# A change to a kernel

A Trainium2 kernel in raw Bass. Each change is traced through the code before it is run; then its result is given, and at the end why.

## The inputs

From the reference program:

~~~python
kernel_name = 'mk_seq_postln_d2_jaxref_r8_1ad02a'
~~~

The reference program's inputs, by name, type and shape:

~~~text
L0_attn_x: float32 [4, 512, 256]
L0_attn_Wq: float32 [256, 256]
L0_attn_Wk: float32 [256, 256]
L0_attn_Wv: float32 [256, 256]
L0_attn_Wo: float32 [256, 256]
L0_attn_Wb: float32 [256, 16]
L0_ffn_amp_w: float32 [256, 256]
L0_ffn_amp_b: float32 [256]
L0_ffn_ph_w: float32 [256, 256]
L0_ffn_ph_b: float32 [256]
L0_ffn_ent_w: float32 [2, 256, 1024]
L0_ffn_ent_b: float32 [2, 1024]
L0_ffn_ent_pw: float32 [2, 1024, 256]
L0_ffn_ent_pb: float32 [2, 256]
L0_ffn_path_w: float32 [2, 2, 256, 256]
L0_ffn_path_b: float32 [2, 2, 256]
L0_ffn_phase: float32 [2, 2, 256]
L0_ffn_ln3_g: float32 [2, 256]
L0_ffn_ln3_b: float32 [2, 256]
L0_ffn_ln4_g: float32 [2, 256]
L0_ffn_ln4_b: float32 [2, 256]
L1_attn_c_attn_w: float32 [288, 256]
L1_attn_c_attn_b: float32 [288]
L1_attn_c_proj_w: float32 [256, 256]
L1_attn_c_proj_b: float32 [256]
L1_ffn_Wg: float32 [256, 8]
L1_ffn_W: float32 [8, 256, 256]
L1_ffn_b: float32 [8, 256]
~~~

## The kernel

This version passes the check below. Parts that the changes do not touch are left out, as marked.

~~~python
import itertools
from contextlib import ExitStack
import numpy as np
import concourse.bass as bass
from concourse import mybir
ALU = mybir.AluOpType
ACT = mybir.ActivationFunctionType
AX = mybir.AxisListType
F32 = mybir.dt.float32
BF16 = mybir.dt.bfloat16
I32 = mybir.dt.int32
P = 128
B, N, D, H = 4, 512, 256, 16
HD = D // H
KD = D // P
R = 32
NT = N // R
G4 = 4
NG = NT // G4
# ... lines 20 to 25 left out
E = 8
# ... lines 27 to 32 left out
    def sem(name):
        held.append(nc.alloc_semaphore(prefix + name))
        return held[-1]
    return sem
def bcast(ap, dims):
    return bass.AP(tensor=ap.tensor, offset=ap.offset, ap=[list(ap.ap[0])] + [list(d) for d in dims])
def rows_bcast(dram, offset, n):
    return bass.AP(tensor=dram.tensor, offset=dram.offset + offset, ap=[[0, P], [1, n]])
# ... lines 41 to 53 left out
def heads_stored(eng, g, i):
    eng.wait_ge(g.q_st[i], 16 * NG // 2)
    eng.wait_ge(g.k_st[i], 16 * 4 * NG // 2)
def phase_qkv(nc, g):
    with ExitStack() as ctx:
        sb = lambda n, s, d=F32: ctx.enter_context(nc.sbuf_tensor(n, s, d))
        sem = semaphores(nc, ctx, "")
# ... lines 61 to 63 left out
        xT = sb("l0_xT", [P, G4, KD, P])
# ... lines 65 to 71 left out
        ld_x, ld_w, ld_i, ld_c = [sem(f"x_loaded{q}") for q in range(NG)], sem("w_loaded"), sem("identity_loaded"), sem("rope_loaded")
# ... lines 73 to 78 left out
        ps = g.ps
# ... lines 80 to 86 left out
        def _(sp):
# ... lines 88 to 90 left out
            sp.dma_start(g.idf[:, :], g.ident_d).then_inc(ld_i, 16)
# ... lines 92 to 98 left out
            for q in range(NG):
                if q == LAST:
                    sp.wait_ge(beta_ok, 2 * NG)
# ... lines 102 to 108 left out
        def _(act):
# ... lines 110 to 112 left out
            def transposed(c):
# ... lines 114 to 116 left out
                nc.scalar.copy(xT[:, c % G4, :, :], ps[:, c % 2, 0:KD * P].rearrange("p (k m) -> p k m", k=KD)).then_inc(xT_sb, 1)
            def rows(c):
# ... lines 119 to 121 left out
                nc.scalar.copy(qk[:, c % 8, :], ps[:, 2 + c % 2, :]).then_inc(qk_sb, 1)
            def k_operands(c):
                q, o = c // G4, c % G4 * R
                act.wait_ge(kT_ps, c + 1)
                nc.scalar.copy(g.KT[:, :, c, :], ps[:, 6, :].rearrange("p (g m) -> p g m", g=HG)).then_inc(kk_sb, 1)
                if q >= 2 and c % G4 == 0:
                    act.wait_ge(g.k_st[q % 2], 16 * 4 * (q // 2))
                nc.scalar.copy(QKT[q % 2][:, 4:8, :, o:o + R], ps[:, 6, :].rearrange("p (x b i) -> p x b i", x=4, b=B)).then_inc(kk_sb, 1)
            def exp(q):
                be = g.beta[:, q * G4:(q + 1) * G4, :]
                act.wait_ge(v_sb, (q + 1) * G4)
                nc.scalar.activation(be, be, ACT.Exp, scale=-1.0).then_inc(bexp, 1)
# ... lines 134 to 137 left out
            def k_rows(q):
                act.wait_ge(kn_ok, q + 1)
                nc.scalar.copy(g.VK[:, q * G4:(q + 1) * G4, :, HD:2 * HD], g.KBP[:, q * G4:(q + 1) * G4, :, 0:HD]).then_inc(kr_ok, 1)
# ... lines 141 to 155 left out
            act.wait_ge(kk_sb, 2 * G4 * NG)
# ... lines 157 to 166 left out
        def key_rows(eng, engine, q):
# ... lines 168 to 171 left out
            engine.tensor_tensor(g.KBP[:, gs, :, 0:HD], kv, bcast(ss[:, :, :], [[H, G4], [1, H], [0, HD]]), ALU.mult).then_inc(kn_ok, 1)
            eng.wait_ge(kn_ok, q + 1)
            eng.wait_ge(beta_ok, 2 * q + 2)
            engine.tensor_tensor(g.KBP[:, gs, :, HD:2 * HD], g.KBP[:, gs, :, 0:HD], bcast(g.beta[:, gs, :], [[H, G4], [1, H], [0, HD]]), ALU.mult).then_inc(kb_ok, 1)
        @block.vector
        def _(dve):
# ... lines 178 to 205 left out
            def beta_steps(q):
                be = g.beta[:, q * G4:(q + 1) * G4, :]
                dve.wait_ge(bexp, q + 1)
                nc.vector.tensor_scalar(be, be, 0.5, 0.5, ALU.mult, ALU.add).then_inc(beta_ok, 1)
                dve.wait_ge(beta_ok, 2 * q + 1)
                nc.vector.reciprocal(be, be).then_inc(beta_ok, 1)
            def keys(q):
# ... lines 213 to 217 left out
                nc.vector.reciprocal(ss[:, :, :], ss[:, :, :]).then_inc(rs_ok, 1)
# ... lines 219 to 311 left out
    ps = g.ps
# ... lines 313 to 315 left out
        sb = lambda n, s, d=F32: both.enter_context(nc.sbuf_tensor(n, s, d))
# ... lines 317 to 326 left out
def delta_blocks(nc, g, ps, UW, VC, IS, eye, own):
    with ExitStack() as ctx:
        sb = lambda n, s, d=F32: ctx.enter_context(nc.sbuf_tensor(n, s, d))
        sem = semaphores(nc, ctx, "")
# ... lines 331 to 385 left out
        def _(pe):
# ... lines 387 to 404 left out
            def columns():
                pe.wait_ge(g.early_ld, 16 * len(VECS))
                nc.tensor.transpose(bank("cols")[:, 0:NVEC], g.vec_rows[0:NVEC, :], g.idf[0:NVEC, 0:NVEC]).then_inc(e_ps, 1)
# ... lines 408 to 415 left out
            def ent_products(l):
                pe.wait_ge(e_ok, E_AT[f"T{l}_3"] + 1)
                for m in range(KD):
# ... lines 419 to 421 left out
                    nc.tensor.matmul(o[:, m * P:(m + 1) * P], g.idf[:, :], g.idf[:, :], start=False, stop=True).then_inc(e_ps, 1)
# ... lines 423 to 451 left out
        def _(dve):
# ... lines 453 to 459 left out
            for x in range(2):
                dve.wait_ge(l_ok[x], 16 * 2 * B)
                for j in range(0, CH, 4):
                    lj = L[:, x, j:j + 4, :, j + 1:]
                    nc.vector.tensor_tensor(lj, lj, bcast(bl[:, j:j + 4, H2 * x:H2 * x + H2], [[H, 4], [1, H2], [0, CH - 1 - j]]), ALU.mult).then_inc(la_ok, 1)
# ... lines 465 to 483 left out
        def _(act):
            for u in range(2 * NP):
# ... lines 486 to 488 left out
                for b in range(2, B):
                    diagonal(nc.scalar.copy, u, b).then_inc(at_ok[1], 1)
            def taken(step, dst, n):
                act.wait_ge(e_ps, E_AT[step] + 1)
                nc.scalar.copy(dst, e_bank(step)[:, 0:n]).then_inc(e_ok, 1)
# ... lines 494 to 508 left out
            for u in range(NP):
                act.wait_ge(uw_ps, u + 1)
                uw_rows(nc.scalar.copy, u).then_inc(uw_ok[1], 1)
# ... lines 512 to 515 left out
            for u in range(NP + 1, 2 * NP, 2):
                act.wait_ge(uw_ps, u + 1)
                uw_rows(nc.scalar.copy, u).then_inc(uw_ok[1], 1)
# ... lines 519 to 521 left out
        def _(pool):
# ... lines 523 to 537 left out
            for f in range(2):
                nc.gpsimd.tensor_copy(IS[:, f, :, :, :].rearrange("p q b e -> p (q b) e"), bcast(eye[:, :], [[0, 2 * B], [1, HD]])).then_inc(start_ok, 1)
# ... lines 540 to 571 left out
def delta_scan(nc, g, ps, UW, VA, VC, IS, eye, own, NV, NB2, OT):
    with ExitStack() as ctx:
        sem = semaphores(nc, ctx, "")
        mask_ld, ones_ok = sem("mask_loaded"), sem("ones_rows")
        g.maskq = g.forever.enter_context(nc.sbuf_tensor("mask_q_rows", [P, N], F32, side="right"))
        g.QS, g.KS = (g.ring.enter_context(nc.sbuf_tensor(n, [P, g.NS, HG, N], F32, side="right")) for n in ("q_heads", "kb_heads"))
# ... lines 578 to 580 left out
        side = lambda n, s, d=F32: g.ring.enter_context(nc.sbuf_tensor(f"l0_{n}", s, d, side="right"))
# ... lines 582 to 589 left out
        def _(pe):
            def ent_product(m, k):
                o = ent_psum(f"W1_{m}")
                nc.tensor.matmul(o[:, 0:D], g.ewT1[:, k, m * P:(m + 1) * P], g.epw[1][:, k, :], start=(k == 0), stop=False)
                if k == KF - 1:
                    nc.tensor.matmul(o[:, m * P:(m + 1) * P], g.idf[:, :], g.idf[:, :], start=False, stop=True).then_inc(g.e_ps, 1)
# ... lines 596 to 632 left out
        def _(dve):
# ... lines 634 to 639 left out
            for s in range(NB2):
# ... lines 641 to 643 left out
                for f in range(2):
# ... lines 645 to 647 left out
                    nc.vector.tensor_tensor(VA[:, s % NV, f, :, :, :, :].rearrange("p j q b e -> p j q (b e)"), ps[:, 4 * f:4 * f + 4, 0:2 * WB].rearrange("p j (q n) -> p j q n", q=2),
                                            bcast(own[:, s % 2, :], [[0, 4], [0, 2], [1, WB]]), ALU.mult).then_inc(vn_ok[f], 1)
# ... lines 650 to 652 left out
        def _(act):
            for m in range(KD):
                act.wait_ge(g.e_ps, E_AT[f"W1_{m}"] + 1)
                nc.scalar.copy(g.Wf2[:, 1, m, :], ent_psum(f"W1_{m}")[:, 0:D]).then_inc(g.e_ok, 1)
# ... lines 657 to 742 left out
        sb = lambda n, s, d=F32: ctx.enter_context(nc.sbuf_tensor(f"{name}_{n}", s, d))
# ... lines 744 to 758 left out
class Attention:
    def __init__(self, nc, g, ctx, name, OT, QT, KT, streamed, max_row, va, PT, QM, sb):
        sem = semaphores(nc, ctx, f"{name}_")
# ... lines 762 to 765 left out
        self.zero_ok, self.row_ps, self.row_ok = sem("max_rows_zeroed"), sem("score_rows_psum"), sem("score_rows_read")
# ... lines 767 to 778 left out
    def tensor(self, pe, beside_first_rows, rows_stored=None):
        def scoresT(G, u, i, part):
            b, gq, j = G // HG, G % HG, 2 * (u % 2) + i
            if part == 0:
                if SCORE_AT[G, u, i] >= 4:
                    pe.wait_ge(self.x_ok, SCORE_AT[G, u, i] - 3)
                if u == SCORE_ORDER[0] and i == 0:
                    pe.wait_ge(self.row_ok, ROW_AT[G, UNITS, 0] + 1)
# ... lines 787 to 793 left out
        def rows(G, u, i, part):
            b, gq, j = G // HG, G % HG, 2 * (u % 2) + i
            if part == 0:
                if ROW_AT[G, u, i] >= 4:
                    pe.wait_ge(self.row_ok, ROW_AT[G, u, i] - 3)
# ... lines 799 to 806 left out
        def maxT(G):
            pe.wait_ge(self.row_ok, max(ROW_AT[G, UNITS, 0] - 3, ROW_AT[G, ROW_SEQ[-1], 1] + 1))
# ... lines 809 to 826 left out
        def step(S, row):
            for part in range(2):
                for i in range(2):
                    for G, u in S:
                        if part < len(KEYS[u // 2]):
                            scoresT(G, u, i, part)
                    for G, u in row:
                        if part < len(ROWS[u]):
                            rows(G, u, i, part)
# ... lines 836 to 850 left out
    def vector(self, dve):
        dve.wait_ge(self.zero_ok, 1)
        for n, (G, u, i) in enumerate(ROW_AT):
            b, gq = G // HG, G % HG
            dve.wait_ge(self.row_ps, n + 1)
            if u < UNITS:
                c = SLOT * (2 * (u % 2) + i) + self.max_row
                for t, o in ROWS[u]:
                    w = (t + 1) * P
                    last = self.nc.vector.tensor_tensor_reduce(out=self.junk[:, n % 4, o:o + w], in0=self.g.ps[:, self.row_bank(G, u, i), o:o + w], in1=self.g.maskq[:, N - w:N], scale=-1.0,
                                                          scalar=3.0e38, op0=ALU.add, op1=ALU.min, accum_out=self.mx[:, G % 2, t, c:c + 1])
                last.then_inc(self.row_ok, 1)
            else:
                if G >= 2:
                    dve.wait_ge(self.e_ps, 2 * UNITS * (G - 1))
                self.nc.vector.tensor_tensor(self.QM[:, G % 2, :], self.QT(b, gq), self.g.ps[:, self.row_bank(G, UNITS, 0), :], ALU.add).then_inc(self.row_ok, 1)
    def scalar(self, act):
        for n, (G, u, i) in enumerate(SCORE_AT):
# ... lines 869 to 875 left out
            else:
                _, q0, q1 = PV_TURNS[i]
                act.wait_ge(self.pv_ok, len(PV_TURNS) * G + i + 1)
                self.nc.scalar.copy(self.OT[:, gq, q0 // R:q1 // R, R * b:R * b + R], self.g.ps[:, self.e_bank(G, UNITS, i), q0:q1].rearrange("p (c i) -> p c i", i=R)).then_inc(self.x_ok, 1)
# ... lines 880 to 888 left out
class LayerNorm:
    def __init__(self, nc, ctx, name, eps, ring=4):
        self.nc, self.ring = nc, ring
        sb = lambda n, s: ctx.enter_context(nc.sbuf_tensor(f"{name}_{n}", s, F32))
        sem = semaphores(nc, ctx, f"{name}_")
        self.eps = eps
        self.st, self.mv, self.sd, self.rs = sb("stats", [P, ring, 6]), sb("mean_var", [P, ring, 2]), sb("std", [P, ring, 1]), sb("rstd", [P, ring, 1])
        self.nm, self.nm_ok = sb("neg_mean_rstd", [P, ring, 1]), sem("neg_mean_rstd_ok")
        self.st_ok, self.mv_ok, self.sd_ok, self.rs_ok, self.y_ok = sem("stats_ok"), sem("mean_var_ok"), sem("std_ok"), sem("rstd_ok"), sem("normalized")
    def stats(self, dve, n, x):
        nc, s = self.nc, n % self.ring
        if n >= self.ring:
            dve.wait_ge(self.y_ok, n + 1 - self.ring)
        nc.vector.bn_stats(self.st[:, s, :], x).then_inc(self.st_ok, 1)
# ... lines 903 to 910 left out
    def rstd(self, dve, n):
        dve.wait_ge(self.sd_ok, n + 1)
        self.nc.vector.reciprocal(self.rs[:, n % self.ring, :], self.sd[:, n % self.ring, :]).then_inc(self.rs_ok, 1)
# ... lines 914 to 918 left out
    def apply_act(self, act, n, out, x):
        s = n % self.ring
        act.wait_ge(self.nm_ok, n + 1)
        self.nc.scalar.activation(out, x, ACT.Identity, scale=self.rs[:, s, :], bias=self.nm[:, s, :]).then_inc(self.y_ok, 1)
# ... lines 923 to 926 left out
def phase_out_proj(nc, g, OT):
    with ExitStack() as ctx:
        sb = lambda n, s, d=F32: ctx.enter_context(nc.sbuf_tensor(f"l1p_{n}", s, d))
        sem = semaphores(nc, ctx, "l1p_")
        ps = g.ps
        W, bias = g.cpT, g.cpb
        rec, on, onT = sb("inv_sum", [P, 2, H]), sb("heads", [P, 2, D]), sb("headsT", [P, 2, KD, P])
        o_ps, rec_ok, on_ok, t_ps, t_sb, y_ps, u_ok, b_ok = (sem("rows_psum"), sem("inv_sum_ok"), sem("heads_ok"), sem("headsT_psum"), sem("headsT_sbuf"),
                                                           sem("proj_psum"), sem("residual_added"), sem("bias_added"))
        zero, zero_ok = sb("zeros", [P, ZW]), sem("zeros_ok")
        gate_ld, x_ps, x_sb = sem("gate_loaded"), sem("xT_psum"), sem("xT_sbuf")
        ln = LayerNorm(nc, ctx, "l1p", g.eps[:, 0:1])
        block = ctx.enter_context(nc.Block())
        LAG = 7
        @block.sync
        def _(sp):
            sp.dma_start(g.Wg[:, :, :], g.d["L1_ffn_Wg"].rearrange("(k p) n -> p k n", p=P)).then_inc(gate_ld, 16)
            sp.wait_ge(zero_ok, 1)
# ... lines 945 to 951 stand in the diff
            sp.wait_ge(g.zero_st, 16 * NZERO)
        @block.tensor
        def _(pe):
            def rows(c):
                if c >= 2:
                    pe.wait_ge(on_ok, c - 1)
                for q in range(HG):
                    last = nc.tensor.transpose(ps[:, c % 2, q * P:(q + 1) * P], OT[:, q, c, :], g.idf[:, :])
                last.then_inc(o_ps, 1)
            def headsT(c):
# ... lines 962 to 964 left out
                for k in range(KD):
                    last = nc.tensor.transpose(ps[:, 2 + c % 2, k * P:(k + 1) * P], on[:, c % 2, k * P:(k + 1) * P], g.idf[:, :])
                last.then_inc(t_ps, 1)
            def project(c):
                pe.wait_ge(t_sb, c + 1)
                if c >= 2:
                    pe.wait_ge(u_ok, c - 1)
# ... lines 972 to 974 left out
            def xpose(c):
                pe.wait_ge(ln.y_ok, c + 1)
                if c:
                    pe.wait_ge(x_sb, c)
                for k in range(KD):
                    last = nc.tensor.transpose(ps[:, 6, k * P:(k + 1) * P], g.XR[:, c, k * P:(k + 1) * P], g.idf[:, :])
                last.then_inc(x_ps, 1)
            def logits(c):
# ... lines 983 to 985 left out
                for k in range(KD):
                    last = nc.tensor.matmul(ps[:, 7, c * E:(c + 1) * E], g.xTm[:, c, k, :], g.Wg[:, k, :], start=(k == 0), stop=(k == KD - 1))
# ... lines 988 to 1003 left out
        def _(dve):
            def heads(c):
# ... lines 1006 to 1009 left out
                nc.vector.reciprocal(rec[:, c % 2, :], v[:, :, HD]).then_inc(rec_ok, 1)
                dve.wait_ge(rec_ok, c + 1)
                nc.vector.tensor_tensor(on[:, c % 2, :].rearrange("p (h e) -> p h e", h=H), v[:, :, 0:HD],
                                        bcast(rec[:, c % 2, :], [[1, H], [0, HD]]), ALU.mult).then_inc(on_ok, 1)
            def residual(c):
                dve.wait_ge(y_ps, c + 1)
                dve.wait_ge(b_ok, c + 1)
                nc.vector.tensor_tensor(g.X[:, c, :], g.X[:, c, :], ps[:, 4 + c % 2, 0:D], ALU.add).then_inc(u_ok, 1)
            for c in range(NT + 4):
                if c < NT:
                    heads(c)
                if 4 <= c:
                    ln.rstd(dve, c - 4)
                if 2 <= c < NT + 2:
                    residual(c - 2)
                if 4 <= c:
                    ln.shift(dve, c - 4)
                if 2 <= c < NT + 2:
                    dve.wait_ge(u_ok, c - 1)
                    ln.stats(dve, c - 2, g.X[:, c - 2, :])
                    ln.mean_var(dve, c - 2)
        @block.scalar
        def _(act):
            for c in range(NT + LAG):
                if c < NT:
# ... lines 1035 to 1037 left out
                    nc.scalar.copy(onT[:, c % 2, :, :], ps[:, 2 + c % 2, 0:KD * P].rearrange("p (k m) -> p k m", k=KD)).then_inc(t_sb, 1)
# ... lines 1039 to 1042 left out
                if c >= LAG:
                    act.wait_ge(x_ps, c - LAG + 1)
                    nc.scalar.copy(g.xTm[:, c - LAG, :, :], ps[:, 6, 0:KD * P].rearrange("p (k m) -> p k m", k=KD)).then_inc(x_sb, 1)
# ... lines 1046 to 1065 left out
def load_vectors(sp, g):
    for n, w in VECS:
        v = g.d["L0_ffn_" + n]
        sp.dma_start(g.vec_rows[VEC0[n]:VEC0[n] + w, :], bass.AP(tensor=v.tensor, offset=v.offset, ap=[[P, w], [1, P]])).then_inc(g.early_ld, 16)
# ... lines 1070 to 1078 left out
def phase_proj_weights(nc, g, OT):
    with ExitStack() as ctx:
        sb = lambda n, s, d=F32: ctx.enter_context(nc.sbuf_tensor(f"l0p_{n}", s, d))
        sem = semaphores(nc, ctx, "l0p_")
        ps = g.ps
# ... lines 1084 to 1095 left out
        o_ps, rec_ok, on_ok, t_ps, t_sb, y_ps, u_ok = (sem("rows_psum"), sem("inv_sum_ok"), sem("heads_ok"), sem("headsT_psum"), sem("headsT_sbuf"), sem("proj_psum"), sem("residual_added"))
# ... lines 1097 to 1099 left out
        ln = LayerNorm(nc, ctx, "l0p", g.eps[:, 0:1])
# ... lines 1101 to 1116 left out
        def _(pe):
# ... lines 1118 to 1123 left out
            def project(c):
# ... lines 1125 to 1127 left out
                if c >= 2:
                    pe.wait_ge(u_ok, c - 1)
# ... lines 1130 to 1257 left out
        def _(dve):
            def heads(c):
# ... lines 1260 to 1263 left out
                nc.vector.reciprocal(rec[:, c % 2, :], hv[:, :, HD]).then_inc(rec_ok, 1)
                dve.wait_ge(rec_ok, c + 1)
                nc.vector.tensor_tensor(on[:, c % 2, :].rearrange("p (h e) -> p h e", h=H), hv[:, :, 0:HD], bcast(rec[:, c % 2, :], [[1, H], [0, HD]]), ALU.mult).then_inc(on_ok, 1)
            def tile(c):
                if 4 <= c:
                    ln.rstd(dve, c - 4)
                if 2 <= c < NT + 2:
# ... lines 1271 to 1273 left out
                    nc.vector.tensor_tensor(g.X[:, c - 2, :], g.X[:, c - 2, :], ps[:, 4 + c % 2, 0:D], ALU.add).then_inc(u_ok, 1)
# ... lines 1275 to 1278 left out
                if 2 <= c < NT + 2:
                    dve.wait_ge(u_ok, c - 1)
# ... lines 1281 to 1286 left out
            def step(ins):
                n[0] += 1
                ins.then_inc(mod_st, 1)
                dve.wait_ge(mod_st, n[0])
# ... lines 1291 to 1311 left out
            def path_weights(l):
                o = ready(f"mod{l}")
                dve.wait_ge(g.path_ld, 16 * 4)
                nc.vector.tensor_tensor(pw[:, l, 0, :, :], pw[:, l, 0, :, :], bcast(o[:, 0:D], [[0, KD], [1, D]]), ALU.mult).then_inc(path_st, 1)
                nc.vector.tensor_tensor(pw[:, l, 1, :, :], pw[:, l, 1, :, :], bcast(o[:, D:], [[0, KD], [1, D]]), ALU.mult).then_inc(free(f"mod{l}"), 1)
# ... lines 1317 to 1320 left out
                for k in range(KD):
                    wd = Wf[2 * l + 1][:, k, k * P:(k + 1) * P]
                    nc.vector.tensor_tensor(wd, wd, g.idf[:, :], ALU.add).then_inc(path_st, 1)
# ... lines 1324 to 1405 left out
        def _(act):
            def tile(c):
                if c < NT:
# ... lines 1409 to 1411 left out
                    nc.scalar.copy(onT[:, c % 2, :, :], ps[:, 2 + c % 2, 0:KD * P].rearrange("p (k m) -> p k m", k=KD)).then_inc(t_sb, 1)
# ... lines 1413 to 1419 left out
            def next_T(s, m):
                n = f"A{s}_{m}"
                nc.scalar.copy(A[s - 1][:, m, 0:D + s - 1], ready(n)[:, 0:D + s - 1]).then_inc(free(n), 1)
            def next_M(s):
                dst = g.M[:, :, (s - 1) * D:s * D] if s < 4 else g.M4[:, :, :]
                nc.scalar.copy(dst, ready(f"M{s}").rearrange("p (k n) -> p k n", k=KD)).then_inc(free(f"M{s}"), 1)
# ... lines 1426 to 1428 left out
            nc.scalar.copy(A[0][:, :, 0:D], ready("A1").rearrange("p (k n) -> p k n", k=KD)).then_inc(free("A1"), 1)
# ... lines 1430 to 1449 left out
            nc.scalar.copy(g.DR[:, :], ready("D4")[:, 0:D]).then_inc(free("D4"), 1)
# ... lines 1451 to 1458 left out
        def _(pool):
# ... lines 1460 to 1462 left out
            nc.gpsimd.tensor_tensor(cen[:, 0, :], cen[:, 0, :], g.idf[:, :], ALU.add).then_inc(const_ok, 1)
# ... lines 1464 to 1481 left out
def phase_ffn(nc, g):
    with ExitStack() as ctx:
        sb = lambda n, s, d=F32: ctx.enter_context(nc.sbuf_tensor(f"ffn_{n}", s, d))
        sem = semaphores(nc, ctx, f"ffn_")
        ps = g.ps
# ... lines 1487 to 1489 left out
        xT = sb("xT", [P, 4, KD, P])
# ... lines 1491 to 1496 left out
        m_ps, sq_ok, ie_ok, ch_ok, sr_ok = sem("products_psum"), sem("squares_summed"), sem("inner_products_sbuf"), [sem(f"deviation_sums{q}") for q in range(NG)], sem("deviation_roots")
        y_ps, y_sq, s4_ok, r4_ok, hz_ok, xb_ok, fx_ok = (sem("y_psum"), sem("y_squares"), sem("std4_ok"), sem("rstd4_ok"), sem("h_rows"), sem("x_plus_beta"), sem("x_plus_h"))
        ln = LayerNorm(nc, ctx, "ffnln", g.eps[:, 0:1])
# ... lines 1500 to 1508 left out
        def _(pe):
# ... lines 1510 to 1586 left out
            def l1_x(c):
                n = L1T + 5 + c
                pe.wait_ge(t_sb, n - 1)
                pe.wait_ge(ln.y_ok, c + 1)
# ... lines 1591 to 1602 left out
        def _(act):
            def l1_weights(j):
# ... lines 1605 to 1607 left out
                if j == 0:
                    act.wait_ge(h0_ok, NG)
                    act.wait_ge(w_pad, 1)
                if j < 2:
                    nc.scalar.copy(g.wq[:, :, 2 * j:2 * j + 2, :, 0:HD].rearrange("p k x j e -> p k (x j) e"), src.rearrange("p k (h e) -> p k h e", e=HD)).then_inc(t_sb, 1)
                elif j == 2:
                    nc.scalar.copy(g.wq[:, :, HG, :, 0:HD], bass.AP(tensor=src.tensor, offset=src.offset, ap=[list(src.ap[0]), [P, KD], [0, 4], [1, HD]]))
                    nc.scalar.copy(g.wq[:, :, HG, 0:2, V_ROW:V_ROW + HD // 2], src[:, :, HD:2 * HD].rearrange("p k (s e) -> p k s e", s=2)).then_inc(t_sb, 1)
                else:
                    nc.scalar.copy(g.cpT[:, :, (j - 3) * P:(j - 2) * P], src).then_inc(t_sb, 1)
            def l1_x(c):
                n = L1T + 5 + c
                act.wait_ge(t_ps, n + 1)
                nc.scalar.copy(g.xT1[:, :, :, c * R:(c + 1) * R], ps[:, n % 2, 0:KD * P].rearrange("p (k b i) -> p k b i", k=KD, b=B)).then_inc(t_sb, 1)
            def evac(kind, c):
                n = T_AT[kind, c]
                act.wait_ge(t_ps, n + 1)
                if kind == "s":
                    if c >= 2:
                        act.wait_ge(y_ps, 4 * (c - 1))
                    nc.scalar.copy(sT[:, c % 2, :], ps[:, n % 2, 0:P]).then_inc(t_sb, 1)
                else:
# ... lines 1630 to 1632 left out
                    nc.scalar.copy(dst, ps[:, n % 2, 0:KD * P].rearrange("p (k m) -> p k m", k=KD)).then_inc(t_sb, 1)
# ... lines 1634 to 1709 left out
        def _(dve):
# ... lines 1711 to 1736 left out
                def step(ins):
                    n[0] += 1
                    ins.then_inc(ch_ok[q], 1)
                    if n[0] not in (1, 5, 13, 14):
                        dve.wait_ge(ch_ok[q], n[0])
# ... lines 1742 to 1764 left out
            def last_rows(c):
                dve.wait_ge(s4_ok, c + 1)
                nc.vector.reciprocal(rs[:, c:c + 1], sd[:, c:c + 1]).then_inc(r4_ok, 1)
# ... lines 1768 to 1770 left out
                dve.wait_ge(xb_ok, c + 1)
# ... lines 1772 to 1807 left out
        def _(pool):
            for c in range(NT):
                pool.wait_ge(t_ps, T_AT["x", c] + 1)
                nc.gpsimd.tensor_tensor(g.X[:, c, :], g.X[:, c, :], g.gb_last[:, 1, :], ALU.add).then_inc(xb_ok, 1)
            pool.wait_ge(h0_ok, NG)
            nc.gpsimd.memset(g.wq[:, :, :, :, :], 0.0).then_inc(w_pad, 1)
V_ROW = HD + 1
def load_l1_qkv(sp, g):
# ... lines 1816 to 1821 left out
    cb = d["L1_attn_c_attn_b"]
    sp.dma_start(g.qk_bias[:, :], g.slot_one_d).then_inc(g.l1_ld, 16)
    sp.wait_ge(g.l1_ld, 16 * 5)
    for j in range(4):
        for x in range(HG + 1):
            o = HD * (4 * x + j) if x < HG else D
            sp.dma_start(g.qk_bias[SLOT * j:SLOT * j + HD, x:x + 1], bass.AP(tensor=cb.tensor, offset=o, ap=[[1, HD], [1, 1]])).then_inc(g.l1_ld, 16)
    for s in range(2):
        r = SLOT * s + V_ROW
        sp.dma_start(g.qk_bias[r:r + HD // 2, HG:HG + 1], bass.AP(tensor=cb.tensor, offset=D + HD + HD // 2 * s, ap=[[1, HD // 2], [1, 1]])).then_inc(g.l1_ld, 16)
    sp.dma_start(g.cpb[:, :], rows_bcast(d["L1_attn_c_proj_b"], 0, D)).then_inc(g.l1_ld, 16)
L1_LOADS = 5 + 4 * (HG + 1) + 3
def phase_l1_qkv(nc, g):
    with ExitStack() as ctx:
        sem = semaphores(nc, ctx, f"l1q_")
        ps = g.ps
        q_ps, q_sb, v_ps, v_ok, one = sem("qT_psum"), sem("qT_sbuf"), sem("v_psum"), sem("v_ok"), sem("ones")
# ... lines 1839 to 1841 left out
        def _(pe):
            def values(b):
# ... lines 1844 to 1846 left out
                for t in range(4):
                    last = nc.tensor.transpose(ps[:, 6 + b % 2, t * P:(t + 1) * P], g.KT1[:, b, t * P:(t + 1) * P], g.idf[:, :])
# ... lines 1849 to 1862 left out
                dst = g.QT1[:, x, b, :] if x < HG else g.KT1[:, b, :]
                nc.scalar.activation(dst, ps[:, 4 + u % 2, :], ACT.Identity, bias=g.qk_bias[:, x:x + 1]).then_inc(q_sb, 1)
        @block.vector
        def _(dve):
            nc.vector.memset(g.VA1[:, :, HD:2 * HD], 1.0).then_inc(one, 1)
            for b in range(B):
                dve.wait_ge(v_ps, b + 1)
# ... lines 1870 to 1876 stand in the diff
ROUTE = list(itertools.accumulate((0, NT, E * E, NTS, NT, P)))
def phase_moe(nc, g):
    with ExitStack() as ctx:
        sb = lambda n, s, d=F32: ctx.enter_context(nc.sbuf_tensor(f"moe_{n}", s, d))
        sem = semaphores(nc, ctx, f"moe_")
        ps = g.ps
        We, be, XR, rt = g.We, g.be, g.XR, g.route
        lim, below, tile_no, row_no, before = (rt[:, ROUTE[i]:ROUTE[i + 1]] for i in range(5))
        lg, pr, oh = sb("logits", [P, NT, E]), sb("exps", [P, NT, E]), sb("choice", [P, NT, E])
        mxl, sm, first = sb("max", [P, NT]), sb("sum", [P, NT]), sb("first_rank", [P, NT])
        run = sb("choices_so_far", [P, 2, NT, E])
        cm, tl, tm, st, en = (sb("over_limit", [P, E, NT]), sb("tiles", [P, E]), sb("tiles_below", [P, E, E]), sb("first_tile", [P, E]), sb("end_tile", [P, E]))
# ... lines 1889 to 1896 stand in the diff
        head_ok = sem("first_tiles_copied")
        or_ok, gt, ex_ok, id_ok, pre_ps, cnt_ps, slot_ok, expert_ok = (sem("order_ok"), sem("gate_steps"), sem("exps_ok"), sem("row_numbers"), sem("before_psum"), sem("count_psum"),
                                                                      sem("slots_ok"), sem("experts_ok"))
        sorted_st, x_ld = sem("rows_sorted"), [sem(f"sorted_loaded{i}") for i in range(len(LOADS))]
        t_ps, t_sb, y_ps, u_ok, row_ok = sem("sortedT_psum"), sem("sortedT_sbuf"), sem("expert_psum"), sem("residual_added"), sem("row_int_ok")
        out_st = g.out_stored
        ln = LayerNorm(nc, ctx, "moeln", g.eps[:, 0:1], 8)
# ... lines 1904 to 1906 left out
        def _(sp):
            sp.wait_ge(sorted_st, 16 * NT)
            for i, (t0, n) in enumerate(LOADS):
                if i % 2 == 0:
                    sp.dma_start(xs[:, t0:t0 + n, :], g.sorted_d[t0 * P:(t0 + n) * P].rearrange("(t p) n -> p t n", p=P)).then_inc(x_ld[i], 16)
# ... lines 1912 to 1914 left out
        def _(pe):
            pe.wait_ge(gt, 6)
            pe.wait_ge(g.route_ld, 16)
            nc.tensor.matmul(ps[:, 0, 0:NT * E], before, oh[:, :, :].rearrange("p c e -> p (c e)"), start=True, stop=False)
            pe.wait_ge(gt, 10)
            pe.wait_ge(head_ok, 4)
# ... lines 1921 to 1939 stand in the diff
            def sortedT(t):
                pe.wait_ge(x_ld[load_of[t]], 16)
                if t == 0:
                    pe.wait_ge(slot_ok, 1)
                if t >= 2:
                    pe.wait_ge(t_sb, t - 1)
                for k in range(KD):
                    last = nc.tensor.transpose(ps[:, 2 + t % 2, k * P:(k + 1) * P], xs[:, t, k * P:(k + 1) * P], g.idf[:, :])
                last.then_inc(t_ps, 1)
            def product(t):
# ... lines 1950 to 1958 stand in the diff
                if t + 1 < NTS:
                    sortedT(t + 1)
                product(t)
        @block.scalar
# ... lines 1963 to 1971 stand in the diff
                    act.dma_start(xs[:, t0:t0 + n, :], g.sorted_d[t0 * P:(t0 + n) * P].rearrange("(t p) n -> p t n", p=P)).then_inc(x_ld[i], 16)
            for t in range(NTS + 5):
                if t < NTS:
                    act.wait_ge(t_ps, t + 1)
                    if t >= 2:
                        act.wait_ge(y_ps, t - 1)
                    nc.scalar.copy(xT[:, t % 2, :, :], ps[:, 2 + t % 2, 0:KD * P].rearrange("p (k m) -> p k m", k=KD)).then_inc(t_sb, 1)
                if 2 <= t < NTS + 2:
                    ln.std(act, t - 2)
                if 5 <= t:
# ... lines 1982 to 2001 stand in the diff
                pool.wait_ge(ln.y_ok, t + 1)
                pool.wait_ge(row_ok, t + 1)
                nc.gpsimd.indirect_dma_start(out=g.out.rearrange("b n d -> (b n) d"), out_offset=bass.IndirectOffsetOnAxis(ap=row[:, t:t + 1], axis=0), in_=yo[:, t % 4, :], in_offset=None,
                                             bounds_check=B * N - 1, oob_is_err=False).then_inc(out_st[t % 4], 16)
        @block.vector
        def _(dve):
            per_tile = lambda t: bcast(t[:, :], [[1, NT], [0, E]])
            n = [0]
            def step(ins):
                n[0] += 1
                ins.then_inc(gt, 1)
                dve.wait_ge(gt, n[0])
            dve.wait_ge(g.logits_ps, 1)
            step(nc.vector.tensor_copy(lg[:, :, :], ps[:, 7, 0:NT * E].rearrange("p (c e) -> p c e", c=NT)))
            step(nc.vector.tensor_reduce(mxl[:, :], lg[:, :, :], AX.X, ALU.max))
            step(nc.vector.tensor_tensor(lg[:, :, :], lg[:, :, :], per_tile(mxl), ALU.subtract))
            dve.wait_ge(or_ok, E)
            step(nc.vector.scalar_tensor_tensor(out=oh[:, :, :], in0=lg[:, :, :], scalar=0.0, in1=bcast(order[:, :], [[0, NT], [1, E]]), op0=ALU.is_equal, op1=ALU.mult))
            step(nc.vector.tensor_reduce(first[:, :], oh[:, :, :], AX.X, ALU.max))
            step(nc.vector.tensor_tensor(oh[:, :, :], oh[:, :, :], per_tile(first), ALU.is_equal))
            was = oh
            for i in range(4):
                z, now = 1 << i, run[:, (i + 1) % 2, :, :]
                nc.vector.tensor_copy(now[:, 0:z, :], was[:, 0:z, :]).then_inc(head_ok, 1)
                step(nc.vector.tensor_tensor(now[:, z:, :], was[:, z:, :], was[:, 0:NT - z, :], ALU.add))
                dve.wait_ge(head_ok, i + 1)
# ... lines 2028 to 2035 stand in the diff
            step(nc.vector.tensor_reduce(tl[:, :], cm[:, :, :], AX.X, ALU.add))
            step(nc.vector.tensor_tensor(tm[:, :, :], bcast(tl[:, :], [[0, E], [1, E]]), below.rearrange("p (e x) -> p e x", e=E), ALU.mult))
            step(nc.vector.tensor_reduce(st[:, :], tm[:, :, :], AX.X, ALU.add))
            dve.wait_ge(pre_ps, 1)
            step(nc.vector.scalar_tensor_tensor(out=pf[:, :, :], in0=bcast(st[:, :], [[0, NT], [1, E]]), scalar=float(P), in1=ps[:, 0, 0:NT * E].rearrange("p (c e) -> p c e", c=NT),
                                                op0=ALU.mult, op1=ALU.add))
# ... lines 2042 to 2050 stand in the diff
            step(nc.vector.tensor_scalar(ef[:, :], ef[:, :], float(E - 1), None, ALU.min))
            nc.vector.tensor_copy(expert[:, :], ef[:, :]).then_inc(expert_ok, 1)
# ... lines 2053 to 2066 stand in the diff
                    ln.mean_var(dve, t)
def program(nc, g, upto=99):
    with ExitStack() as ctx:
        sb = lambda n, s, d=F32: ctx.enter_context(nc.sbuf_tensor(n, s, d))
        g.ps = ctx.enter_context(nc.psum_tensor("psum", [P, 8, 512], F32))
        g.out_stored = [ctx.enter_context(nc.semaphore(f"output_stored{i}")) for i in range(4)]
        g.X = sb("x_rows", [P, NT, D])
        g.idf = sb("identity", [P, P])
# ... lines 2075 to 2084 left out
        late = [0, KD * B * N]
# ... lines 2086 to 2092 left out
        with ExitStack() as c2:
            sb2 = lambda n, s, d=F32: c2.enter_context(nc.sbuf_tensor(n, s, d))
# ... lines 2095 to 2100 left out
            g.x_ld = ctx.enter_context(nc.semaphore("x_loaded_again"))
            g.vec_rows = sb2("vector_rows", [NVEC, P])
            with ExitStack() as c3:
                g.kt_or_probs = c3.enter_context(nc.sbuf_tensor("kT_or_probs", [P, 2 * 4 * PTW], F32))
# ... lines 2105 to 2111 left out
                g.Wf2, g.cols, g.ebias = (ctx.enter_context(nc.sbuf_tensor(n, s, F32, side="right")) for n, s in (("ent_products", [P, 2, KD, D]), ("vector_columns", [P, NVEC]), ("ent_bias", [P, 2, KD])))
# ... lines 2113 to 2115 left out
            g.ca, g.cp, g.cpb, g.qk_bias = (ctx.enter_context(nc.sbuf_tensor(n, s, F32, side="right")) for n, s in (("c_attn", [P, 3, D]), ("c_proj", [P, KD, D]), ("c_proj_b", [P, D]), ("qk_bias", [P, HG + 1])))
# ... lines 2117 to 2119 left out
            with ExitStack() as raw:
                g.pw = raw.enter_context(nc.sbuf_tensor("path_w", [P, 2, 2, KD, D], F32))
# ... lines 2122 to 2127 left out
        g.We, g.Wg = sb("expert_w", [P, KD, E, D]), sb("gate_w", [P, KD, E])
        g.route_ld, g.zero_st = ctx.enter_context(nc.semaphore("routing_consts_loaded")), ctx.enter_context(nc.semaphore("sorted_zeroed"))
        g.we_ld, g.logits_ps = ctx.enter_context(nc.semaphore("expert_weights_loaded")), ctx.enter_context(nc.semaphore("logits_psum"))
        g.xTm = g.rows32k[:, 0:NT * KD * P].rearrange("p (c k m) -> p c k m", c=NT, k=KD)
        with ExitStack() as c2:
            sb2 = lambda n, s, d=F32: c2.enter_context(nc.sbuf_tensor(n, s, d))
            OT = sb2("l1_heads_out", [P, HG, NT, P])
            with ExitStack() as c3:
                g.QT1 = c3.enter_context(nc.sbuf_tensor("l1_q_heads", [P, HG, B, N], F32, side="right"))
# ... lines 2137 to 2143 stand in the diff
        phase_moe(nc, g)
def consts():
    low = np.float32(-3e38)
    q, k = np.arange(P)[:, None], np.arange(P)[None, :]
    slot = np.arange(P)[:, None] % SLOT
    col, own = np.arange(HD)[None, :], np.arange(2 * B * HD)[None, :]
    inv = (1.0 / (np.float32(10000.0) ** (np.arange(0, HD, 2, dtype=np.float32) / np.float32(HD)))).astype(np.float32)
    th = (np.arange(N, dtype=np.float32)[:, None] * inv).astype(np.float32)
    cos, sin = np.cos(th), np.sin(th)
    lay = lambda a: np.ascontiguousarray(np.tile(a.reshape(NT, R, HD).transpose(1, 0, 2), (B, 1, 1)), dtype=np.float32)
    return {
        "ident": np.eye(P, dtype=np.float32),
        "maskq": np.concatenate([np.zeros((P, N - P), np.float32), np.where(k > q, low, np.float32(0))], 1),
        "chain": np.concatenate([np.where(slot == col, 1, 0), np.where(slot >= HD, -1, 0),
                                 np.where((q // R == own // HD % B) & (q % R // CH == own // (B * HD)), 1, 0)], 1).astype(np.float32),
        "route": np.concatenate([np.tile(P * np.arange(NT), (P, 1)), np.tile(np.tril(np.ones((E, E)), -1).reshape(1, -1), (P, 1)), np.tile(np.arange(NTS), (P, 1)),
                                 2 * B * N - (N * (q // R) + R * np.arange(NT)[None, :] + q % R), q < k], 1).astype(np.float32),
        "ones": np.ones((1, N), np.float32),
# ... lines 2162 to 2164 left out
_INS = ["L0_attn_x", "L0_attn_Wq", "L0_attn_Wk", "L0_attn_Wv", "L0_attn_Wo", "L0_attn_Wb", "L0_ffn_amp_w", "L0_ffn_amp_b",
        "L0_ffn_ph_w", "L0_ffn_ph_b", "L0_ffn_ent_w", "L0_ffn_ent_b", "L0_ffn_ent_pw", "L0_ffn_ent_pb", "L0_ffn_path_w",
        "L0_ffn_path_b", "L0_ffn_phase", "L0_ffn_ln3_g", "L0_ffn_ln3_b", "L0_ffn_ln4_g", "L0_ffn_ln4_b",
        "L1_attn_c_attn_w", "L1_attn_c_attn_b", "L1_attn_c_proj_w", "L1_attn_c_proj_b", "L1_ffn_Wg", "L1_ffn_W", "L1_ffn_b"]
def build(nc, arrays, upto=99):
# ... lines 2170 to 2173 left out
    g.ident_d, g.maskq_d, g.slot_one_d, g.chain_d, g.route_d, g.ones_d, g.cos_d, g.sin_d = (d[n] for n in ("ident", "maskq", "slot_one", "chain", "route", "ones", "cos", "sin"))
    g.out = nc.dram_tensor("out_0_dram", (B, N, D), F32, kind="ExternalOutput").ap()
    scratch = lambda n, s, t: nc.dram_tensor(n, s, t, kind="Internal").ap()
    g.heads_d = scratch("heads_scratch", (2, P, HG * B * N), F32)
    g.gram_d, g.inv_d = scratch("gram_scratch", (2, P, 2, NT * P), F32), scratch("inverse_scratch", (2, P, CH * P), F32)
    g.beta_d = scratch("beta_scratch", (P, NT * H), F32)
    g.sorted_d = scratch("sorted_scratch", (NTS * P, XW), F32)
# ... lines 2181 to 2190 left out
~~~

## The check

Each version is built for the chip and then run in the instruction-level simulator with its race detector on. The run must end, and the outputs must be finite and agree with the reference within bounds. A version can fail by a data race, a semaphore race, a deadlock, NaN or inf, wrong values, a read of memory that it has not written, or a refusal by the build. The simulator fills memory that was never written with NaN and refuses most reads of bytes that still belong to an earlier tile.

## Change 1, to the kernel above

~~~diff
--- before.py
+++ after.py
@@ -945,7 +945,7 @@
             for i in range(NZERO):
                 sp.dma_start(bass.AP(tensor=g.sorted_d.tensor, offset=g.sorted_d.offset + i * P * ZW, ap=[[ZW, P], [1, ZW]]), zero[:, :]).then_inc(g.zero_st, 16)
             sp.dma_start(g.route[:, :], g.route_d).then_inc(g.route_ld, 16)
-            sp.dma_start(g.be[:, :], g.d["L1_ffn_b"]).then_inc(g.we_ld, 16)
+            sp.dma_start(g.be[:, :, :].rearrange("p e n -> p (e n)"), bass.AP(tensor=g.d["L1_ffn_b"].tensor, offset=g.d["L1_ffn_b"].offset, ap=[[0, 1], [1, E * D]])).then_inc(g.we_ld, 16)
             for e in range(E):
                 sp.dma_start(g.We[:, :, e, :], g.d["L1_ffn_W"][e].rearrange("(k p) n -> p k n", p=P)).then_inc(g.we_ld, 16)
             sp.wait_ge(gate_ld, 16)
@@ -1870,7 +1870,7 @@
                 src = ps[:, 6 + b % 2, :].rearrange("p (t s e) -> p t s e", t=4, s=4)[:, :, 0:2, V_ROW:V_ROW + HD // 2]
                 nc.vector.tensor_copy(g.VA1[:, 4 * b:4 * b + 4, 0:HD].rearrange("p t (s e) -> p t s e", s=2), src).then_inc(v_ok, 1)
 NTS = NT + E - 1
-XW = 2 * D + 2
+XW = D + 2
 LOADS = [(t, 1) for t in range(4)] + [(t, 2) for t in range(4, 12, 2)] + [(12, 4), (16, 4), (20, 3)]
 NZERO, ZW = NTS, XW
 NFILL = 10
@@ -1889,8 +1889,6 @@
         pf, pos, slot = sb("slots", [P, NT, E]), sb("slot", [P, NT]), sb("slot_int", [P, NT], I32)
         te, expert = sb("tiles_past", [P, NTS, E]), sb("tile_expert", [P, NTS], I32)
         ef = sb("tile_expert_f", [P, NTS])
-        cb, cT = sb("combine", [P, NT, E]), sb("combineT", [E, NT, P])
-        ct_ps, ct_sb, b_ps, xb_ok = sem("combineT_psum"), sem("combineT_sbuf"), sem("bias_psum"), sem("bias_added")
         order, ones = sb("order", [P, E]), sb("ones", [P, P])
         xs, row = sb("sorted_rows", [P, NTS, XW]), sb("row_int", [P, NTS], I32)
         xT, yo = sb("sorted_T", [P, 2, KD, P]), sb("out_rows", [P, 4, D])
@@ -1921,19 +1919,8 @@
             pe.wait_ge(or_ok, E + 1)
             nc.tensor.matmul(ps[:, 1, 0:E], ones[:, :], run[:, 0, NT - 1, :], start=True, stop=True).then_inc(cnt_ps, 1)
             nc.tensor.matmul(ps[:, 0, E:NT * E], ones[:, :], run[:, 0, 0:NT - 1, :].rearrange("p c e -> p (c e)"), start=False, stop=True).then_inc(pre_ps, 1)
-            pe.wait_ge(gt, 13)
             pe.wait_ge(g.we_ld, 16 * (1 + E))
-            for q in range(NG):
-                for j in range(G4):
-                    last = nc.tensor.transpose(ps[0:E, 2 + q, j * P:(j + 1) * P], cb[:, q * G4 + j, :], g.idf[:, :])
-                last.then_inc(ct_ps, 1)
-            for c in range(NT):
-                if c % G4 == 0:
-                    pe.wait_ge(ct_sb, c // G4 + 1)
-                if c >= 2:
-                    pe.wait_ge(xb_ok, c - 1)
-                nc.tensor.matmul(ps[:, 6 + c % 2, 0:D], cT[:, c, :], be[:, :], start=True, stop=True).then_inc(b_ps, 1)
-            pe.wait_ge(xb_ok, NT)
+            pe.wait_ge(sorted_st, 16 * (NT - 3))
             for i in range(NFILL):
                 nc.tensor.matmul(ps[:, 6 + i % 2, :], g.idf[:, :], We[:, i % 2, 0:2, :].rearrange("p e n -> p (e n)"), start=True, stop=True)
             pe.wait_ge(expert_ok, 1)
@@ -1950,9 +1937,10 @@
                 e = pe.value_load(expert[0:1, t:t + 1], min_val=0, max_val=E - 1)
                 if t >= 2:
                     pe.wait_ge(u_ok, t - 1)
+                nc.tensor.matmul(ps[:, 4 + t % 2, 0:D], ones[0:1, :], be[:, bass.ds(e, 1), :].rearrange("p e n -> p (e n)"), start=True, stop=False)
                 pe.wait_ge(t_sb, t + 1)
                 for k in range(KD):
-                    last = nc.tensor.matmul(ps[:, 4 + t % 2, 0:D], xT[:, t % 2, k, :], We[:, k, bass.ds(e, 1), :].rearrange("p e n -> p (e n)"), start=(k == 0), stop=(k == KD - 1))
+                    last = nc.tensor.matmul(ps[:, 4 + t % 2, 0:D], xT[:, t % 2, k, :], We[:, k, bass.ds(e, 1), :].rearrange("p e n -> p (e n)"), start=False, stop=(k == KD - 1))
                 last.then_inc(y_ps, 1)
             sortedT(0)
             for t in range(NTS):
@@ -1963,9 +1951,6 @@
         def _(act):
             act.wait_ge(gt, 3)
             nc.scalar.activation(pr[:, :, :], lg[:, :, :], ACT.Exp).then_inc(ex_ok, 1)
-            for q in range(NG):
-                act.wait_ge(ct_ps, q + 1)
-                nc.scalar.copy(cT[:, q * G4:(q + 1) * G4, :], ps[0:E, 2 + q, :].rearrange("p (c m) -> p c m", c=G4)).then_inc(ct_sb, 1)
             act.wait_ge(sorted_st, 16 * NT)
             for i, (t0, n) in enumerate(LOADS):
                 if i % 2:
@@ -1982,20 +1967,19 @@
                     s = t - 5
                     if s >= 4:
                         act.wait_ge(out_st[s % 4], 16 * (s // 4))
-                    ln.apply_act(act, s, yo[:, s % 4, :], xs[:, s, D:2 * D])
+                    ln.apply_act(act, s, yo[:, s % 4, :], xs[:, s, 0:D])
         @block.gpsimd
         def _(pool):
             for e in range(E):
                 nc.gpsimd.memset(order[:, e:e + 1], float(E - e)).then_inc(or_ok, 1)
             nc.gpsimd.memset(ones[:, :], 1.0).then_inc(or_ok, 1)
             pool.wait_ge(g.route_ld, 16)
-            nc.gpsimd.tensor_copy(XR[:, :, 2 * D + 1], row_no).then_inc(id_ok, 1)
+            nc.gpsimd.tensor_copy(XR[:, :, D + 1], row_no).then_inc(id_ok, 1)
             pool.wait_ge(g.zero_st, 16 * NZERO)
             pool.wait_ge(gt, 12)
             pool.wait_ge(id_ok, 1)
             pool.wait_ge(slot_ok, 1)
             for c in range(NT):
-                pool.wait_ge(xb_ok, c + 1)
                 nc.gpsimd.indirect_dma_start(out=g.sorted_d, out_offset=bass.IndirectOffsetOnAxis(ap=slot[:, c:c + 1], axis=0), in_=XR[:, c, :], in_offset=None,
                                              bounds_check=NTS * P - 1, oob_is_err=False).then_inc(sorted_st, 16)
             for t in range(NTS):
@@ -2028,8 +2012,7 @@
                 was = now
             dve.wait_ge(ex_ok, 1)
             step(nc.vector.tensor_reduce(sm[:, :], pr[:, :, :], AX.X, ALU.add))
-            step(nc.vector.reciprocal(XR[:, :, 2 * D], sm[:, :]))
-            step(nc.vector.tensor_tensor(cb[:, :, :], oh[:, :, :], bcast(XR[:, 0, 2 * D:2 * D + 1], [[XW, NT], [0, E]]), ALU.mult))
+            step(nc.vector.reciprocal(XR[:, :, D], sm[:, :]))
             dve.wait_ge(cnt_ps, 1)
             dve.wait_ge(g.route_ld, 16)
             step(nc.vector.tensor_tensor(cm[:, :, :], bcast(ps[:, 1, 0:E], [[1, E], [0, NT]]), bcast(lim, [[0, E], [1, NT]]), ALU.is_gt))
@@ -2042,9 +2025,6 @@
             step(nc.vector.tensor_tensor(pf[:, :, :], pf[:, :, :], oh[:, :, :], ALU.mult))
             step(nc.vector.tensor_reduce(pos[:, :], pf[:, :, :], AX.X, ALU.add))
             nc.vector.tensor_copy(slot[:, :], pos[:, :]).then_inc(slot_ok, 1)
-            for c in range(NT):
-                dve.wait_ge(b_ps, c + 1)
-                nc.vector.tensor_tensor(XR[:, c, D:2 * D], XR[:, c, 0:D], ps[:, 6 + c % 2, 0:D], ALU.add).then_inc(xb_ok, 1)
             step(nc.vector.tensor_tensor(en[:, :], st[:, :], tl[:, :], ALU.add))
             step(nc.vector.tensor_tensor(te[:, :, :], bcast(tile_no, [[1, NTS], [0, E]]), bcast(en[:, :], [[0, NTS], [1, E]]), ALU.is_ge))
             step(nc.vector.tensor_reduce(ef[:, :], te[:, :, :], AX.X, ALU.add))
@@ -2053,14 +2033,14 @@
             for t in range(NTS + 3):
                 if t < NTS:
                     dve.wait_ge(x_ld[load_of[t]], 16)
-                    nc.vector.tensor_scalar(row[:, t:t + 1], xs[:, t, 2 * D + 1:2 * D + 2], -1.0, float(2 * B * N), ALU.mult, ALU.add).then_inc(row_ok, 1)
+                    nc.vector.tensor_scalar(row[:, t:t + 1], xs[:, t, D + 1:D + 2], -1.0, float(2 * B * N), ALU.mult, ALU.add).then_inc(row_ok, 1)
                     dve.wait_ge(y_ps, t + 1)
-                    nc.vector.scalar_tensor_tensor(out=xs[:, t, D:2 * D], in0=ps[:, 4 + t % 2, 0:D], scalar=xs[:, t, 2 * D:2 * D + 1], in1=xs[:, t, D:2 * D], op0=ALU.mult, op1=ALU.add).then_inc(u_ok, 1)
+                    nc.vector.scalar_tensor_tensor(out=xs[:, t, 0:D], in0=ps[:, 4 + t % 2, 0:D], scalar=xs[:, t, D:D + 1], in1=xs[:, t, 0:D], op0=ALU.mult, op1=ALU.add).then_inc(u_ok, 1)
                 if 3 <= t:
                     ln.rstd(dve, t - 3)
                 if t < NTS:
                     dve.wait_ge(u_ok, t + 1)
-                    ln.stats(dve, t, xs[:, t, D:2 * D])
+                    ln.stats(dve, t, xs[:, t, 0:D])
                 if 3 <= t:
                     ln.shift(dve, t - 3)
                 if t < NTS:
@@ -2137,7 +2117,7 @@
                 g.KT1 = c3.enter_context(nc.sbuf_tensor("l1_k_heads", [P, B, N], F32, side="right"))
                 phase_l1_qkv(nc, g)
                 phase_attention(nc, g, "l1", OT, lambda b, gq: g.QT1[:, gq, b, :], lambda b, gq: g.KT1[:, b, :], False, HD, lambda b, kb, h: g.VA1[:, 4 * b + kb, :])
-            g.XR, g.route, g.be = (ctx.enter_context(nc.sbuf_tensor(n, s, F32, side="right")) for n, s in (("rows_and_choice", [P, NT, XW]), ("routing_consts", [P, ROUTE[-1]]), ("expert_b", [E, D])))
+            g.XR, g.route, g.be = (ctx.enter_context(nc.sbuf_tensor(n, s, F32, side="right")) for n, s in (("rows_and_choice", [P, NT, XW]), ("routing_consts", [P, ROUTE[-1]]), ("expert_b", [1, E, D])))
             phase_out_proj(nc, g, OT)
             if upto <= 5:
                 return
~~~

### Trace

1. Hunks in order.
 - `phase_out_proj`: the bias load now fills `g.be` as `[1, E, D]` from one row of E*D values; `we_ld` still gets 16.
 - `XW` goes from 2D+2 = 514 to D+2 = 258. `ZW`, the DRAM scratch `g.sorted_d`, `XR` and `xs` follow it.
 - `cb`, `cT` and the semaphores `ct_ps`, `ct_sb`, `b_ps`, `xb_ok` go.
 - PE: the combine transposes (banks 2 to 5) and bias products (banks 6, 7) go. `pe.wait_ge(sorted_st, 16 * (NT - 3))` now stands before the filler matmuls.
 - `product(t)`: a one-row bias matmul opens the group in bank 4 + t%2, and the k products use `start=False`.
 - ACT: the `cT` copies go; `apply_act` reads `xs[:, s, 0:D]`.
 - Pool: the row number moves to column D+1, and the per-row `xb_ok` wait goes.
 - DVE: the reciprocal moves to column D; the `cb` step and the bias-add loop go; the final residual is in place on columns 0:D.
 - `g.be` is allocated `[1, E, D]`.

2. Bias load and shapes. The destination `[1, 2048]` matches a source of `[[0, 1], [1, 2048]]`. DRAM `L1_ffn_b` is read as E rows of D, so flat order gives expert e at e*D. `we_ld` totals 16*(1+8) = 144, which PE awaits before any use of `be`. Right.

3. Numbering of `gt`. Steps: 1 copy of logits, 2 max, 3 subtract, 4 choice, 5 first, 6 equality, 7 to 10 the four prefix adds, 11 sum, 12 reciprocal. The removed `cb` step was 13, and only the removed PE wait used 13. `pool.wait_ge(gt, 12)` therefore still means that the reciprocal in `XR[:, :, D]` is done. PE's 6 and 10 and ACT's 3 come earlier. Closed.

4. Does the scatter read finished `XR` rows without `xb_ok`? Columns 0:D come from the previous phase; `xpose` there waits `ln.y_ok` for each c before PE reads `XR`, the logits follow, and DVE begins with `dve.wait_ge(g.logits_ps, 1)`. Pool's `gt` 12 follows from that. Column D is covered by `gt` 12, column D+1 by `id_ok`, the slots by `slot_ok`, the zero fill by `zero_st`. Every byte of the 258 columns has a writer.

5. Width check. The zeroing sends NTS = 23 blocks of P*258 values, exactly `NTS * P` rows of `XW`. For a padding row everything is 0: scale 0, residual 0 + 0*bias = 0, variance 0 plus eps, and the row number is 2BN = 4096, above the bound B*N-1, so the store is dropped. Harmless.

6. Arithmetic. Before: x + (1/sum)*bias + (1/sum)*(xW). Now: (bias + xW)*(1/sum) + x. These agree for a chosen expert with weight 1/sum.

7. New matmul operand. `ones[0:1, :]` is `[1, 128]`, stationary with K = 1; `be[:, ds(e,1), :]` becomes `[1, 256]`, moving, also partition 0. The output is 128 by 256 fp32, 1 KiB of one bank. Ones are written by Pool, and `pe.wait_ge(or_ok, E + 1)` comes earlier. The register `e` comes from `value_load` just before, after `expert_ok`. The bias matmul has `start=True`, so the later k products accumulate on its columns as the Trainium skill's PSUM page describes for `first_mm`.

8. Bank reuse in `product`. At t = 0, 1 banks 4 and 5 hold nothing of this phase. At t = 2 the opening matmul follows `pe.wait_ge(u_ok, 1)`, DVE's read of bank 4 for t = 0. At t = 22 it waits `u_ok` ≥ 21, which is tile 20. The bias matmul stands after this wait, so moving it ahead of `t_sb` is safe.

9. In-place residual. Does DVE overwrite `xs[:, t, 0:D]` while PE still transposes it? `sortedT(t)` is issued before `product(t)`; PE completes matmuls in order, and DVE waits `y_ps` ≥ t+1. The transposes are over. Statistics wait `u_ok`, and ACT's normalisation follows through LayerNorm's chain.

10. Filler banks. Bank 7 held logits read by DVE step 1, and PE waited `gt` 6. Bank 6 was read by ACT in the earlier phase, before the logits it fed. Nothing reads 6 or 7 afterwards. No collision there.

11. Deadlock? PE now waits for Pool's scatters, which need `gt` 12 and `slot_ok`; `slot_ok` needs `cnt_ps` and `pre_ps`, both issued by PE before the new wait. `zero_st` was finished earlier. No cycle.

12. Space. `be` grows from 1 KiB to 8 KiB per partition, while `XR` loses 16 KiB and `xs` 23 KiB. Net shrinkage.

13. The new wait itself: `pe.wait_ge(sorted_st, 16 * (NT - 3))`, with NT = 16, is 208. The increments come from `for c in range(NT): nc.gpsimd.indirect_dma_start(...).then_inc(sorted_st, 16)`. The removed `pool.wait_ge(xb_ok, c + 1)` was the only printed wait in that loop; now all 16 are issued back to back with no wait between them. Which increments make 208? Any 208 of the 256 single steps. The Trainium skill's DMA page says that a DMA's increment is one step per SDMA engine, that engines finish independently, and that two DMAs in flight sharing one semaphore let a partial count pass before the earlier one has landed. So 208 can be met by different sets, such as scatters 14 to 16 filling in for scatter 1.

14. Is that partial wait used elsewhere? SP and ACT wait the full 256, which only one set meets. The kernel otherwise splits such semaphores: `x_ld[i]` per load, `ld_x` per q, `out_st[t % 4]` with the earlier store awaited before reuse. `sp.wait_ge(g.l1_ld, 16 * 5)` precedes the issue of the later loads, so it is unambiguous. The new one has no such ordering.

15. Does the wait guard data? Only fillers follow, reading `idf` and `We`; `sortedT` has its own `x_ld` wait. So values stay right, and the hazard is purely that of an ambiguous semaphore, which the check counts as a failure of its own kind.

16. Weighing. Data flow, shapes, banks and numbering hold. The single exposed place is the wait for 208 of 256 on a semaphore fed by sixteen unordered scatters. It depends on whether the detector takes one Pool queue as completing in order; the skill says DMAs on one engine are not so ordered. The forecast is a semaphore race, with a real chance of a pass.

Verdict before the run: it fails with a semaphore race (chance of passing: 36 in 100).

### Result

The version failed with a semaphore race.

~~~text
SemaphoreRace: PE (I-13234) waits for semaphore $135 moe_rows_sorted >= 208, which can be met by Pool (I-14200) (incremented it to 16), Pool (I-14203) (incremented it to 32), Pool (I-14206) (incremented it to 48), Pool (I-14209) (incremented it to 64), Pool (I-14212) (incremented it to 80), Pool (I-14215) (incremented it to 96), Pool (I-14218) (incremented it to 112), Pool (I-14221) (incremented it to 128), Pool (I-14224) (incremented it to 144), Pool (I-14227) (incremented it to 160), Pool (I-14230) (incremented it to 176), Pool (I-14233) (incremented it to 192), Pool (I-14236) (incremented it to 208) and also by Pool (I-14209) (incremented it to 64), Pool (I-14212) (incremented it to 80), Pool (I-14215) (incremented it to 96), Pool (I-14218) (incremented it to 112), Pool (I-14221) (incremented it to 128), Pool (I-14224) (incremented it to 144), Pool (I-14227) (incremented it to 160), P
~~~

## Trying a fix

Step 13 found it: PE's `moe_rows_sorted >= 208` is reachable by Pool's first thirteen scatters or another set; the message is cut mid-list. Waiting for `16 * NT`, as SP and ACT do, leaves one set; a second semaphore would touch more lines.

~~~diff
--- before.py
+++ after.py
@@ -1921,5 +1921,5 @@
             nc.tensor.matmul(ps[:, 0, E:NT * E], ones[:, :], run[:, 0, 0:NT - 1, :].rearrange("p c e -> p (c e)"), start=False, stop=True).then_inc(pre_ps, 1)
             pe.wait_ge(g.we_ld, 16 * (1 + E))
-            pe.wait_ge(sorted_st, 16 * (NT - 3))
+            pe.wait_ge(sorted_st, 16 * NT)
             for i in range(NFILL):
                 nc.tensor.matmul(ps[:, 6 + i % 2, :], g.idf[:, :], We[:, i % 2, 0:2, :].rearrange("p e n -> p (e n)"), start=True, stop=True)
~~~

All sixteen scatters now count towards 256, so no increment is left over to stand in for another. Pool needs nothing that PE issues after this wait: `cnt_ps` and `pre_ps` come earlier, so no cycle arises. The fillers start later, but only PE order depends on them. The remaining risk is a fault hidden by the first, most likely around the one-row bias matmul or the narrower rows; the trace's steps 7 to 9 argue against it. Chance of passing: 87 in 100.

The patched version passed the check.

The run confirms the repair: the wait is now met only by all 16 scatters, and no second fault shows; it was not run on a chip. The patch orders more than needed: the fillers can no longer overlap the last three scatters. The forecast's "Pool needs nothing that PE issues after this wait" holds for the scatters only: Pool's stores wait `ln.y_ok`, which follows PE's later products. There is still no cycle.

## Why change 1 failed

An increment that a wait for at least a count leaves out, and that could stand in for a counted one, is safe only if it is ordered after the wait, or after the increments that the wait counts. The last three scatters are ordered after neither. Before the change PE stood at `pe.wait_ge(xb_ok, NT)`, a full count, and every printed wait on `sorted_st` asked for all 16 scatters.

Only the checker objects: a chip would compute the same values (not run).

The trace in hindsight. The forecast was right, and step 13 decided it. Step 14 correctly set apart the full waits for 256, and step 15 correctly found that the wait guards no data.

The result settles the open doubt of step 16: the detector does not take scatters on one Pool queue as completing in order. The pass of the patched version bears out steps 7 to 9 and 11: the bias matmul, the in-place residual and the order of the waits held in the run.

To carry over. When a change adds a wait for part of the total on a semaphore that several instructions raise, check whether only one set of increments can reach that count; where an increment left out is ordered neither after the wait nor after the counted ones, wait for the full total or use a separate signal.
